# A change to a kernel

A Trainium2 kernel in Tile. Each change is traced through the code before it is run; then its result is given, and at the end why.

## The inputs

From the reference program:

~~~python
kernel_name = 'mk_decoder_postln_d1_seqx_r4_0be323'
~~~

The reference program's inputs, by name, type and shape:

~~~text
x: float32 [16, 256, 256]
ctx_1024: float32 [16, 256, 256]
L0_attn_A: float32 [256]
L0_attn_B: float32 [256, 256]
L0_attn_W: float32 [256, 256]
L0_attn_b: float32 [256]
L0_xattn_Wq: float32 [256, 256]
L0_xattn_bq: float32 [256]
L0_xattn_Wk: float32 [256, 256]
L0_xattn_bk: float32 [256]
L0_xattn_Wv: float32 [256, 256]
L0_xattn_bv: float32 [256]
L0_xattn_Wo: float32 [256, 256]
L0_xattn_bo: float32 [256]
L0_ffn_router_w1: float32 [256, 128]
L0_ffn_router_w2: float32 [128, 16]
L0_ffn_w1: float32 [16, 256, 512]
L0_ffn_w2: float32 [16, 256, 512]
L0_ffn_w3: float32 [16, 512, 256]
~~~

## The kernel

This version passes the check below. Parts that the changes do not touch are left out, as marked.

~~~python
from contextlib import ExitStack
import concourse.bass as bass
import concourse.tile as tile
from concourse import mybir
from concourse.masks import make_identity
from concourse._compat import with_exitstack
F32 = mybir.dt.float32
F32R = mybir.dt.float32r
I32 = mybir.dt.int32
U32 = mybir.dt.uint32
AF = mybir.ActivationFunctionType
ALU = mybir.AluOpType
AX = mybir.AxisListType
PSUM = bass.MemoryType.PSUM
DRAM = bass.MemoryType.DRAM
P = 128
B, S, D = 16, 256, 256
H, DK = 16, 16
WINDOW = 50
E, DFF, RH = 16, 512, 128
CAP = 64
HALF = P // E
PAIRS = B // 2
EPS = 1e-5
# ... lines 25 to 34 stand in the diff
    while live:
        for g in list(live):
            try:
                next(g)
            except StopIteration:
                live.remove(g)
def chain(*gens):
    for g in gens:
        yield from g
@with_exitstack
def decoder_layer(ctx: ExitStack, tc: tile.TileContext, a: dict, out: bass.AP):
    nc = tc.nc
    const = ctx.enter_context(tc.tile_pool(name="const", bufs=1))
    small = ctx.enter_context(tc.tile_pool(name="small", bufs=4))
    dram = ctx.enter_context(tc.tile_pool(name="dram", bufs=1, space=DRAM))
    keep = ctx.enter_context(tc.tile_pool(name="keep", bufs=1))
    ps_m = ctx.enter_context(tc.tile_pool(name="ps_m", bufs=2, space=PSUM))
# ... lines 52 to 57 stand in the diff
    ident = const.tile([P, P], F32, name="ident")
    make_identity(nc, ident)
    identr = const.tile([P, P], F32R, name="identr")
    dve.tensor_copy(identr, ident)
    neghalf = const.tile([P, 4], F32, name="neghalf")
    pool.memset(neghalf, -0.5)
    mask = const.tile([P, 164], F32, name="mask")
    pool.memset(mask, 0.0)
    for half in range(2):
        rows = mask[64 * half : 64 * half + 64]
        for sign in (1, -1):
            pool.affine_select(
                out=rows, in_=rows, pattern=[[sign, 164]], compare_op=ALU.is_ge,
# ... lines 71 to 76 stand in the diff
    idx_g = const.tile([P, E, PAIRS], I32, name="idx_g")
    wgt = const.tile([P, E, PAIRS], F32, name="wgt")
    x2d = [dram.tile([2 * S, D], F32, name=f"x2d_{j}") for j in range(PAIRS)]
    accd = [dram.tile([2 * S, D], F32, name=f"accd_{j}") for j in range(PAIRS)]
    def layernorm(dst, y, n, name, last=False):
        st = small.tile([P, n, 6], F32, tag="st", name=f"st_{name}")
        mv = small.tile([P, n, 2], F32, tag="mv", name=f"mv_{name}")
        for c in range(n):
            dve.bn_stats(st[:, c, :], y[:, c, :])
            dve.bn_aggr(mv[:, c, :], st[:, c, :])
        ve = small.tile([P, n], F32, tag="ve", name=f"ve_{name}")
        pool.tensor_scalar(ve, mv[:, :, 1], EPS, None, ALU.add)
        rstd = small.tile([P, n], F32, tag="rstd", name=f"rstd_{name}")
        pool.tensor_tensor(rstd, ve, neghalf[:, :n], ALU.pow)
        if last:
            shift = small.tile([P, n], F32, tag="shift", name=f"shift_{name}")
            dve.scalar_tensor_tensor(shift, mv[:, :, 0], -1.0, rstd, ALU.mult, ALU.mult)
        for c in range(n):
            if last:
                act.activation(
                    dst[:, c, :], y[:, c, :], AF.Identity, bias=shift[:, c : c + 1],
                    scale=rstd[:, c : c + 1],
                )
            else:
                dve.tensor_scalar(
                    dst[:, c, :], y[:, c, :], mv[:, c, 0:1], rstd[:, c : c + 1],
# ... lines 103 to 127 stand in the diff
        rope = wf.tile([P, 2, 2, DK], F32, name="rope")
        WoT = wa.tile([P, 2, 2, D], F32R, name="WoT")
# ... lines 130 to 152 stand in the diff
            for c in range(2):
                for n, src in enumerate((kS[b % 2], qS[b % 2])):
                    nc.tensor.transpose(
                        ps[:, n, c * P : (c + 1) * P],
                        src[:, c, 2 * i : 2 * i + 2].rearrange("p h t d -> p (h t d)"), identr,
# ... lines 158 to 274 stand in the diff
                for c in range(2):
                    nc.tensor.transpose(
# ... lines 277 to 282 stand in the diff
            for c in range(2):
                dve.bn_stats(st[:, c, :], y[:, c, :])
                dve.bn_aggr(mv[:, c, :], st[:, c, :])
            return mv
        def deviation(mv, name):
            ve = small.tile([P, 2], F32, tag="ve", name=f"ve_{name}")
            pool.tensor_scalar(ve, mv[:, :, 1], EPS, None, ALU.add)
            rstd = small.tile([P, 2], F32, tag="rstd", name=f"rstd_{name}")
            pool.tensor_tensor(rstd, ve, neghalf[:, :2], ALU.pow)
            return rstd
        def centred(dst, y, mv, rstd):
            for c in range(2):
                dve.tensor_scalar(
# ... lines 296 to 302 stand in the diff
            hf = DK // 2
            nv, t1v, t2v = (t.rearrange("p c (h d) -> p c h d", d=DK) for t in (n, t1, t2))
            cos = rope[:, :, 0, :].unsqueeze(2).to_broadcast([P, 2, H, DK])
            sin = rope[:, :, 1, :].unsqueeze(2).to_broadcast([P, 2, H, DK])
            eng.tensor_tensor(t1v, nv, cos, ALU.mult)
            yield
# ... lines 309 to 468 stand in the diff
            else:
# ... lines 470 to 476 stand in the diff
            idx = keep.tile([P, CAP], U32, tag="idx", name=f"idx_{half}")
            cur = lg
            for r in range(CAP // 8):
                at = slice(8 * r, 8 * r + 8)
                dve.max(out=top[:, at], in_=cur)
                dve.max_index(out=idx[:, at], in_max=top[:, at], in_values=cur)
                if r < CAP // 8 - 1:
                    rest = keep.tile([P, S], F32, tag="rest", name=f"rest_{half}_{r}", bufs=2)
                    dve.match_replace(
                        out=rest, in_to_replace=top[:, at], in_values=cur, imm_value=LOWEST
                    )
                    cur = rest
                step += 1
                yield step, LATE
            nm = small.tile([P, 1], F32, tag="rm", name=f"rm_{half}")
            dve.tensor_scalar(nm, top[:, 0:1], -1.0, None, ALU.mult)
            ex = keep.tile([P, S], F32, tag="rest", name=f"ex_{half}", bufs=2)
            total = small.tile([P, 1], F32, tag="rt", name=f"rt_{half}")
            act.activation(ex, lg, AF.Exp, bias=nm, accum_out=total)
            pt = keep.tile([P, CAP], F32, tag="pt", name=f"pt_{half}")
            act.activation(pt, top, AF.Exp, bias=nm)
            yield step + 1, LATE
            rt = small.tile([P, 1], F32, tag="rr", name=f"rr_{half}")
            dve.reciprocal(rt, total)
            dve.tensor_scalar(pt, pt, rt, None, ALU.mult)
            sm = small.tile([P, 1], F32, tag="rs", name=f"rs_{half}")
            dve.tensor_reduce(sm, pt, AX.X, ALU.add)
            dve.tensor_scalar(sm, sm, 1e-9, None, ALU.add)
            rs = small.tile([P, 1], F32, tag="ri", name=f"ri_{half}")
            dve.reciprocal(rs, sm)
            yield step + 2, LATE
            twice = keep.tile([P, 2, 2, CAP], F32, tag="twice", name=f"twice_{half}")
            for i in range(2):
                dve.tensor_copy(twice[:, 0, i, :], idx)
# ... lines 511 to 523 stand in the diff
                        dst[rows, :, js].rearrange("p e j -> p j e"), ps[rows, :, i, :],
# ... lines 525 to 591 stand in the diff
                self.gen, self.start = gen, start
                self.at = next(gen)
            def go(self, step, slot):
                while self.at == (step - self.start, slot):
                    now, self.at = self.at, next(self.gen, None)
                    if self.at is None:
# ... lines 598 to 609 stand in the diff
        def slot(step, n):
# ... lines 611 to 633 stand in the diff
    gat = ctx.enter_context(tc.tile_pool(name="gat", bufs=4))
    wpools = [ctx.enter_context(tc.tile_pool(name=f"experts{i}", bufs=1)) for i in range(3)]
    big = ctx.enter_context(tc.tile_pool(name="big", bufs=2))
    mid = ctx.enter_context(tc.tile_pool(name="mid", bufs=3))
    ps_g = ctx.enter_context(tc.tile_pool(name="ps_g", bufs=2, space=PSUM))
    ps_x = ctx.enter_context(tc.tile_pool(name="ps_x", bufs=2, space=PSUM))
    raw_of, matrices, gathered = {}, {}, {}
    def load_expert(e):
        if e >= E:
            return
        r1 = raws.tile([P, 2, DFF], F32, tag="r1", name=f"r1_{e}")
        r2 = raws.tile([P, 2, DFF], F32, tag="r2", name=f"r2_{e}")
        r3 = raws.tile([P, 4, D], F32, tag="r3", name=f"r3_{e}")
# ... lines 647 to 650 left out
    def split_expert(e):
        if e >= E:
            return
        ws = []
        for i, r in enumerate(raw_of.pop(e)):
            w = wpools[e % 3].tile([P, 2] + list(r.shape[1:]), F32R, tag=f"w{i}", name=f"w{i}_{e}")
            ws.append(w)
            for k in range(2):
                n = r.shape[1] // 2
                at = slice(k * n, (k + 1) * n)
                split(w[:, 0, at], w[:, 1, at], r[:, at], act, dve)
                yield
        matrices[e] = ws
        load_expert(e + 2)
    def gather(e, j0, nj):
        xT = big.tile([P, 2, 2, nj * P], F32R, tag="xT", name=f"xT_{e}_{j0}")
        for h in range(nj // 2):
            ps = ps_x.tile([P, 2, 2 * P], F32, tag="x", name=f"ptr_{e}_{j0}_{h}")
            for n in range(2):
                j = j0 + 2 * h + n
                xg = gat.tile([P, D], F32, tag="xg", name=f"xg_{e}_{j}")
                pool.indirect_dma_start(
                    out=xg, out_offset=None, in_=x2d[j][:, :],
                    in_offset=bass.IndirectOffsetOnAxis(ap=idx_g[:, e, j : j + 1], axis=0),
                )
                for k in range(2):
                    nc.tensor.transpose(
                        ps[:, k, n * P : (n + 1) * P], xg[:, k * P : (k + 1) * P], ident
                    )
            at = slice(2 * h * P, 2 * (h + 1) * P)
            split(xT[:, 0, :, at], xT[:, 1, :, at], ps)
            yield
        gathered[e, j0] = xT
    def outputs(e, j0, nj, w3, hT):
        for h in range(nj // 2):
            py = ps_m.tile([P, 2, D], F32, tag="m", name=f"py_{e}_{j0}_{h}")
            for n in range(2):
                at = (2 * h + n) * P
                i = 0
                for f in range(4):
                    for l, r in PASSES:
                        nc.tensor.matmul(
                            py[:, n, :], hT[:, l, f, at : at + P], w3[:, r, f, :],
# ... lines 694 to 696 left out
            for n in range(2):
                j = j0 + 2 * h + n
                y = mid.tile([P, D], F32, tag="y", name=f"y_{e}_{j}", bufs=4)
                act.activation(y, py[:, n, :], AF.Copy, scale=wgt[:, e, j : j + 1])
                pool.indirect_dma_start(
                    out=accd[j][:, :],
                    out_offset=bass.IndirectOffsetOnAxis(ap=idx_g[:, e, j : j + 1], axis=0),
                    in_=y, in_offset=None, compute_op=ALU.add,
# ... lines 705 to 709 left out
    def hidden(e, j0, nj):
        xT = gathered.pop((e, j0))
        w1, w2, w3 = matrices[e]
        cols = nj * P
        hT = big.tile([P, 2, 4, cols], F32R, tag="hT", name=f"eh_{e}_{j0}")
        for f in range(4):
            pair = []
            for w, tag in ((w1, "g"), (w2, "u")):
                ps = ps_g.tile([P, cols], F32, tag=tag, name=f"p{tag}_{e}_{j0}_{f}")
                i = 0
                for k in range(2):
                    for l, r in PASSES:
                        nc.tensor.matmul(
                            ps, w[:, l, k, f * P : (f + 1) * P], xT[:, r, k, :],
# ... lines 724 to 726 left out
                pair.append(ps)
            gate = mid.tile([P, cols], F32, tag="gate", name=f"gate_{e}_{j0}_{f}")
            act.activation(gate, pair[0], AF.Silu)
            h = mid.tile([P, cols], F32, tag="h", name=f"h_{e}_{j0}_{f}")
            dve.tensor_tensor(h, gate, pair[1], ALU.mult)
            split(hT[:, 0, f, :], hT[:, 1, f, :], h)
            yield
            if f == 1 and waiting:
                yield from waiting.pop()
        waiting.append(outputs(e, j0, nj, w3, hT))
    def finish(j):
        x3 = mid.tile([P, 4, D], F32, tag="x3", name=f"x3_{j}", bufs=4)
# ... lines 739 to 750 left out
    for n, unit in enumerate(units):
        side = []
        if n + 1 < len(units):
            side.append(gather(*units[n + 1]))
        if n == 0:
            side += [split_expert(1), routing]
        elif n % 2 and splits:
            side.append(splits.pop(0))
        run(hidden(*unit), *side)
    run(*waiting)
def _rope():
    import numpy as np
    freq = 1.0 / 10000.0 ** (np.arange(0, DK, 2, dtype=np.float32) / np.float32(DK))
    ang = np.arange(S, dtype=np.float32)[:, None] * freq.astype(np.float32)[None, :]
# ... lines 765 to 768 left out
def kernel(**inputs):
# ... lines 770 to 772 left out
    def plain(name):
        return np.ascontiguousarray(inputs[name])
    def turned(name):
        return np.ascontiguousarray(np.swapaxes(np.asarray(inputs[name]), -1, -2))
    host = {
        "x": plain("x"),
        "xT": turned("x"),
        "ctxT": turned("ctx_1024"),
        "A": plain("L0_attn_A"),
        "BT": turned("L0_attn_B"),
# ... lines 783 to 811 left out
~~~

## The check

Each version is built for the chip and then run in the instruction-level simulator with its race detector on. The run must end, and the outputs must be finite and agree with the reference within bounds. A version can fail by a data race, a semaphore race, a deadlock, NaN or inf, wrong values, a read of memory that it has not written, or a refusal by the build. The simulator fills memory that was never written with NaN and refuses most reads of bytes that still belong to an earlier tile. Tile gives a tile its slot at its first write; tiles of one tag take their slots in the order in which the code first writes them, while other ready work may be reordered; a deadlock over slots is found when the kernel is built.

## Change 1, to the kernel above

~~~diff
--- before.py
+++ after.py
@@ -25,10 +25,8 @@
 MASKED = -float(2 ** 30)
 LOWEST = -3.0e38
 HIGHEST = 3.0e38
-AHEAD = 3
+LAG = 6
 KEYS = ((0, 114), (14, 178), (78, 242), (142, 256))
-PCOL = (0, 128 + 14, 384 + 78, 640 + 14)
-PAD = 768
 PASSES = ((0, 0), (0, 1), (1, 0))
 def run(*gens):
     live = list(gens)
@@ -52,6 +50,8 @@
     act, dve, pool = nc.scalar, nc.vector, nc.gpsimd
     def copy(eng, dst, src):
         (eng.copy if eng is act else eng.tensor_copy)(dst, src)
+    def remainder(dst, src):
+        dve.tensor_tensor(dst[:, 1], src, dst[:, 0].bitcast(F32), ALU.subtract)
     def split(hi, lo, src, hi_eng=act, lo_eng=dve):
         copy(hi_eng, hi, src)
         lo_eng.tensor_tensor(lo, src, hi.bitcast(F32), ALU.subtract)
@@ -71,6 +71,7 @@
                 fill=MASKED, base=WINDOW - sign * 50, channel_multiplier=-sign,
             )
     masks = (mask[:, 50:164], mask[:, 0:164], mask[:, 0:164], mask[:, 0:114])
+    maskT = const.tile([P, 2, 192], F32R, name="maskT")
     second = const.tile([P, 1], F32, name="second")
     pool.memset(second[:CAP], 0.0)
     pool.memset(second[CAP:], float(S))
@@ -103,25 +104,24 @@
                     ALU.subtract, ALU.mult,
                 )
     with ExitStack() as actx:
-        io = actx.enter_context(tc.tile_pool(name="io", bufs=2))
-        scr = actx.enter_context(tc.tile_pool(name="scr", bufs=2))
+        io = actx.enter_context(tc.tile_pool(name="io", bufs=1))
+        scr = actx.enter_context(tc.tile_pool(name="scr", bufs=1))
         wf = actx.enter_context(tc.tile_pool(name="wf", bufs=1))
         wa = actx.enter_context(tc.tile_pool(name="wa", bufs=1))
         ring = actx.enter_context(tc.tile_pool(name="ring", bufs=2))
-        ps_s = actx.enter_context(tc.tile_pool(name="ps_s", bufs=2, space=PSUM))
-        ps_t = actx.enter_context(tc.tile_pool(name="ps_t", bufs=2, space=PSUM))
         ps_h = actx.enter_context(tc.tile_pool(name="ps_h", bufs=1, space=PSUM))
-        ps_o = actx.enter_context(tc.tile_pool(name="ps_o", bufs=1, space=PSUM))
+        ps_s = actx.enter_context(tc.tile_pool(name="ps_s", bufs=1, space=PSUM))
+        ps_x = actx.enter_context(tc.tile_pool(name="ps_x", bufs=2, space=PSUM))
+        ps_o = actx.enter_context(tc.tile_pool(name="ps_o", bufs=2, space=PSUM))
         def tiles(where, shape, dt, n, name):
             return [where.tile(shape, dt, name=f"{name}{i}") for i in range(n)]
-        def zero(t):
-            pool.memset(t.bitcast(F32) if t.dtype == F32R else t, 0.0)
+        def fill(t, eng=pool, value=0.0):
+            eng.memset(t.bitcast(F32) if t.dtype == F32R else t, value)
         def both(t):
             return t.to_broadcast([P, 2, D])
-        BT, WT, WkT, WvT = (
-            wf.tile([P, 2, D], F32, name=f"w_{n}") for n in ("BT", "WT", "WkT", "WvT")
+        BT, WT, WkT, WvT, WqT = (
+            wf.tile([P, 2, 2, D], F32R, name=f"w_{n}") for n in ("BT", "WT", "WkT", "WvT", "WqT")
         )
-        WqT = wf.tile([P, 2, 2, D], F32R, name="w_WqT")
         b_s5, bk, bq, bo = (wf.tile([P, 1, D], F32, name=n) for n in ("b_s5", "bk", "bq", "bo"))
         ab = wf.tile([P, 2], F32, name="ab")
         abc = wf.tile([P, 2, S], F32, name="abc")
@@ -130,23 +130,29 @@
         rw1 = keep.tile([P, 2, 2, RH], F32R, name="rw1")
         rw2 = keep.tile([P, 2 * P - E], F32, name="rw2")
         v_ring = tiles(wa, [P, 2, H, 2 * DK], F32, 3, "v")
-        q_ring = tiles(wa, [P, 4, 2, 64], F32R, AHEAD + 2, "qb")
-        p_ring = tiles(wa, [P, PAD], F32, 3, "p")
+        ones = wa.tile([P, 2, 2 * DK], F32, name="ones")
+        k_ring = tiles(wa, [P, 4, S], F32R, 3, "kh")
+        q_ring = tiles(wa, [P, 4, 4, 2, 64], F32R, 3, "qh")
         qS, kS = (tiles(wa, [P, 2, H, 4, DK], F32R, 2, n) for n in ("qS", "kS"))
-        loaded, ready, placed, attended, logits = {}, {}, {}, {}, {}
-        turned, score_ps, prob_ps, probs, sums = {}, {}, {}, {}, {}
+        plain = scr.tile([P, 2, 192], F32, tag="kn", name="plain_mask")
+        pool.memset(plain, 0.0)
+        for c in range(2):
+            for sign in (1, -1):
+                pool.affine_select(
+                    out=plain[:, c], in_=plain[:, c], pattern=[[sign, 192]],
+                    compare_op=ALU.is_ge, fill=MASKED, base=WINDOW - sign * 64 * c,
+                    channel_multiplier=-sign,
+                )
+        dve.tensor_copy(maskT, plain)
+        ready, attended, logits = {}, {}, {}
+        turned, row_ps, maxima_of, col_ps, probs, po_of = {}, {}, {}, {}, {}, {}
         def rows_of(name):
             return a[name].rearrange("(k p) n -> p k n", p=P)
-        def load(b):
-            if b >= B:
-                return
-            xt, xT, ct = (
-                io.tile([P, 2, D], F32, tag=n, name=f"{n}_{b}") for n in ("xt", "xT", "ct")
-            )
-            nc.sync.dma_start(xT, a["xT"][b].rearrange("(k p) s -> p k s", p=P))
-            nc.sync.dma_start(xt, a["x"][b].rearrange("(c p) d -> p c d", p=P))
-            nc.sync.dma_start(ct, a["ctxT"][b].rearrange("(k p) s -> p k s", p=P))
-            loaded[b] = (xt, xT, ct)
+        def load(name, b):
+            t = io.tile([P, 2, D], F32, tag=name, name=f"{name}_{b}")
+            src = a[name][b]
+            nc.sync.dma_start(t, src.rearrange("(k p) n -> p k n", p=P))
+            return t
         def heads(t):
             b, i = divmod(t, 8)
             ps = ps_h.tile([P, 2, S], F32R, tag="h", name=f"qk_{b}_{i}")
@@ -158,117 +164,115 @@
                     )
             turned[t] = ps
         def heads_out(t):
+            n, j = divmod(t, 4)
+            ps = turned.pop(t)
+            act.copy(k_ring[n % 3][:, j], ps[:, 0])
+            for h in range(2):
+                rows = slice(64 * h, 64 * h + 64)
+                act.copy(
+                    q_ring[n % 3][rows, j, :, h, :],
+                    ps[rows, 1].rearrange("p (w q) -> p w q", w=4),
+                )
+        def scores(t, s):
             b, i = divmod(t, 8)
-            ps = turned.pop(t)
-            kq = ring.tile([P, 2, S], F32R, tag="kq", name=f"kq_{b}_{i}", bufs=AHEAD + 2)
-            copy(dve if i % 4 == 3 else act, kq, ps)
-            qT = q_ring[t % len(q_ring)]
-            for hd in range(2):
-                rows = slice(64 * hd, 64 * hd + 64)
-                nc.sync.dma_start(
-                    qT[rows, :, hd, :].bitcast(F32),
-                    kq[rows, 1].bitcast(F32).rearrange("p (w q) -> p w q", w=4),
-                )
-            placed[t] = (qT, kq)
-        def scores(t):
+            n, j = divmod(t, 4)
+            sc = ps_s.tile([P, 2, 164], F32, tag="s", name=f"sc_{b}_{i}_{s}")
+            for w in (2 * s, 2 * s + 1):
+                k0, k1 = KEYS[w]
+                row_ps[t, w] = sc[:, w % 2, : k1 - k0]
+                nc.tensor.matmul(
+                    row_ps[t, w], q_ring[n % 3][:, j, w].rearrange("p h q -> p (h q)"),
+                    k_ring[n % 3][:, j, k0:k1], start=True, stop=True,
+                )
+        def maxima(t, s):
+            n, j = divmod(t, 4)
+            if n not in maxima_of:
+                maxima_of[n] = ring.tile([P, 4, 4], F32, tag="nm", name=f"nm_{n}")
+            for w in (2 * s, 2 * s + 1):
+                n_k = KEYS[w][1] - KEYS[w][0]
+                sn = ring.tile([P, 164], F32, tag="sn", name=f"sn_{t}_{w}", bufs=1)
+                dve.tensor_tensor_reduce(
+                    out=sn[:, :n_k], in0=row_ps.pop((t, w)), in1=masks[w], scale=-1.0,
+                    scalar=HIGHEST, op0=ALU.add, op1=ALU.min,
+                    accum_out=maxima_of[n][:, j, w : w + 1],
+                )
+        def maxima_rows(t):
+            n, j = divmod(t, 4)
+            if j < 3:
+                return
+            ps = ps_h.tile([16, P], F32, tag="h", name=f"nmT_{n}")
+            nc.tensor.transpose(ps, maxima_of.pop(n).rearrange("p j w -> p (j w)"), ident)
+            nr = ring.tile([16, 2, P], F32R, tag="nr", name=f"nr_{n}")
+            split(nr[:, 0], nr[:, 1], ps)
+            for h in range(2):
+                for part in range(2):
+                    at = 64 * h + 48 + part
+                    nc.sync.dma_start(
+                        q_ring[n % 3][at : at + 1, :, :, h, :].bitcast(F32),
+                        nr[:, part, 64 * h : 64 * h + 64].bitcast(F32),
+                    )
+        def columns(t, c):
             b, i = divmod(t, 8)
-            qT, kq = placed.pop(t)
-            for s in range(2):
-                sc = ps_s.tile([P, 2, 164], F32, tag="s", name=f"sc_{b}_{i}_{s}")
-                for j in range(2):
-                    w = 2 * s + j
-                    k0, k1 = KEYS[w]
-                    nc.tensor.matmul(
-                        sc[:, j, : k1 - k0], qT[:, w].rearrange("p h q -> p (h q)"),
-                        kq[:, 0, k0:k1], start=True, stop=True,
-                    )
-                    score_ps[t, w] = sc[:, j, : k1 - k0]
-        def exponents(t):
+            n, j = divmod(t, 4)
+            ps = ps_x.tile([P, 2, 192], F32, tag="x", name=f"st_{b}_{i}_{c}")
+            nc.tensor.matmul(
+                ps, identr, maskT[:, c : c + 1].to_broadcast([P, 2, 192]),
+                start=True, stop=False, skip_group_check=True,
+            )
+            for h in range(2):
+                rows = slice(64 * h, 64 * h + 64)
+                nc.tensor.matmul(
+                    ps[:, h], k_ring[n % 3][rows, j, c * P : (c + 1) * P],
+                    q_ring[n % 3][rows, j, c : c + 3, h, :], start=False, stop=True,
+                    skip_group_check=True,
+                )
+            col_ps[t, c] = ps
+        def exponents(t, c):
             b, i = divmod(t, 8)
-            sn = ring.tile([P, 4, 164], F32, tag="sn", name=f"sn_{b}_{i}")
-            nm = small.tile([P, 4], F32, tag="nm", name=f"nm_{b}_{i}")
-            sm = small.tile([P, 4], F32, tag="sm", name=f"sm_{b}_{i}")
-            p = p_ring[t % len(p_ring)]
-            for w in range(4):
-                n = KEYS[w][1] - KEYS[w][0]
-                dve.tensor_tensor_reduce(
-                    out=sn[:, w, :n], in0=score_ps.pop((t, w)), in1=masks[w],
-                    scale=-(DK ** -0.5), scalar=HIGHEST, op0=ALU.add, op1=ALU.min,
-                    accum_out=nm[:, w : w + 1],
-                )
-                act.activation(
-                    p[:, PCOL[w] : PCOL[w] + n], sn[:, w, :n], AF.Exp,
-                    bias=nm[:, w : w + 1], scale=-1.0, accum_out=sm[:, w : w + 1],
-                )
-            probs[t] = (p, sm)
-        def normalised(t):
-            b, i = divmod(t, 8)
-            p, sm = probs[t]
-            rc = small.tile([P, 4], F32, tag="rc", name=f"rc_{b}_{i}")
-            dve.reciprocal(rc, sm)
-            for ws, n in ((slice(1, 3), 164), (slice(0, 4, 3), 114)):
-                at, step = PCOL[ws.start], (PCOL[2] - PCOL[1], PCOL[3] - PCOL[0])[n == 114]
-                pv = bass.AP(
-                    p.tensor, p.offset + at, [list(p.ap[0]), [step, 2], [1, n]]
-                )
-                pool.tensor_tensor(
-                    pv, pv, rc[:, ws].unsqueeze(2).to_broadcast([P, 2, n]), ALU.mult
-                )
-        def transpose(t):
-            b, i = divmod(t, 8)
-            p, _ = probs.pop(t)
-            prob_ps[t] = []
-            for c, blocks in ((0, (0, 1, 3)), (1, (2, 4, 5))):
-                ps = ps_t.tile([P, 3, 2, 64], F32, tag="t", name=f"pp_{b}_{i}_{c}")
-                for n, blk in enumerate(blocks):
-                    nc.tensor.transpose(
-                        ps[:, n].rearrange("p h q -> p (h q)"), p[:, blk * P : (blk + 1) * P],
-                        ident,
-                    )
-                prob_ps[t].append(ps)
-        def transpose_out(t):
-            b, i = divmod(t, 8)
-            pT = ring.tile([P, 2, 3, 2, 64], F32, tag="pT", name=f"pT_{b}_{i}", bufs=3)
-            for c, ps in enumerate(prob_ps.pop(t)):
-                copy((act, dve)[c], pT[:, c], ps)
-            probs[t, "T"] = pT
-        def values(t):
+            if c == 0:
+                probs[t] = ring.tile([P, 2, 2, 192], F32, tag="pT", name=f"pT_{b}_{i}", bufs=3)
+            act.activation(probs[t][:, c], col_ps.pop((t, c)), AF.Exp, scale=DK ** -0.5)
+        def weighed(t, c, n):
             b, i = divmod(t, 8)
             g, j = divmod(i, 4)
-            pT = probs.pop((t, "T"))
-            v = v_ring[b % 3]
-            if j == 0:
-                sums[b, g] = ps_o.tile([P, S], F32, tag="o", name=f"po_{b}_{g}")
-            po = sums[b, g]
-            for c in range(2):
-                for hd in range(2):
-                    at = 64 * hd + 32 * (j // 2)
-                    nc.tensor.matmul(
-                        po[at : at + 32, 64 * c : 64 * c + 192], v[:, c, 2 * i + hd, :],
-                        pT[:, c, :, hd, :], start=(j % 2 == 0 and c == 0),
-                        stop=(j % 2 == 1 and c == 1), skip_group_check=True,
-                    )
+            if (b, g) not in po_of:
+                po_of[b, g] = ps_o.tile([P, 2, S], F32, tag="o", name=f"po_{b}_{g}")
+            for h in range(2):
+                at = 64 * h + 32 * (j % 2)
+                w = ones[:, j // 2] if n else v_ring[b % 3][:, c, 2 * i + h, :]
+                nc.tensor.matmul(
+                    po_of[b, g][at : at + 32, n, 64 * c : 64 * c + 192], w,
+                    probs[t][:, c, h, :], start=(j < 2 and c == 0 and n == 0),
+                    stop=(j >= 2 and c == 1), skip_group_check=True,
+                )
         def values_out(t):
             b, i = divmod(t, 8)
-            if i % 4 == 3:
-                oT = ring.tile([P, 2, S], F32R, tag="oT", name=f"oT_{b}_{i // 4}")
-                split(oT[:, 0], oT[:, 1], sums.pop((b, i // 4)))
-                attended.setdefault(b, []).append(oT)
-        def project(lhsT, w, name):
-            ps = ps_m.tile([P, 2, D], F32, tag="m", name=f"ps_{name}")
-            for c in range(2):
-                for k in range(2):
-                    nc.tensor.matmul(
-                        ps[:, c, :], lhsT[:, k, c * P : (c + 1) * P], w[:, k, :],
-                        start=(k == 0), stop=(k == 1),
-                    )
-            return ps
-        def project3(ps, lhsTs, ws):
+            g, j = divmod(i, 4)
+            if j < 3:
+                return
+            po = po_of.pop((b, g))
+            rc = ring.tile([P, S], F32, tag="rc", name=f"rc_{b}_{g}", bufs=1)
+            dve.reciprocal(rc, po[:, 1])
+            o = ring.tile([P, S], F32, tag="o", name=f"o_{b}_{g}", bufs=1)
+            dve.tensor_tensor(o, po[:, 0], rc, ALU.mult)
+            oT = ring.tile([P, 2, S], F32R, tag="oT", name=f"oT_{b}_{g}", bufs=3)
+            split(oT[:, 0], oT[:, 1], o, act, pool)
+            attended.setdefault(b, []).append(oT)
+        def project(ps, lhsTs, ws):
             n, last = 0, len(lhsTs) * len(PASSES) - 1
             for lhsT, w in zip(lhsTs, ws, strict=True):
                 for l, r in PASSES:
                     nc.tensor.matmul(ps, lhsT(l), w(r), start=(n == 0), stop=(n == last))
                     n += 1
+        def projected(src, w, name):
+            ps = ps_m.tile([P, 2, D], F32, tag="m", name=f"ps_{name}")
+            for c in range(2):
+                project(
+                    ps[:, c, :],
+                    [lambda l, k=k: src[:, l, k, c * P : (c + 1) * P] for k in range(2)],
+                    [lambda r, k=k: w[:, r, k, :] for k in range(2)],
+                )
+            return ps
         def transposed(src, name):
             ps = ps_m.tile([P, 2, S], F32, tag="m", name=f"ps_{name}")
             for k in range(2):
@@ -277,6 +281,10 @@
                         ps[:, k, c * P : (c + 1) * P], src[:, c, k * P : (k + 1) * P], ident
                     )
             return ps
+        def parts(src, tag, b, bufs=1):
+            t = scr.tile([P, 2, 2, S], F32R, tag=tag, name=f"{tag}_{b}", bufs=bufs)
+            split(t[:, 0], t[:, 1], src, act, dve if b < 1 else pool)
+            return t
         def statistics(y, name):
             st = small.tile([P, 2, 6], F32, tag="st", name=f"st_{name}")
             mv = small.tile([P, 2, 2], F32, tag="mv", name=f"mv_{name}")
@@ -296,7 +304,7 @@
                     dst[:, c, :], y[:, c, :], mv[:, c, 0:1], rstd[:, c : c + 1],
                     ALU.subtract, ALU.mult,
                 )
-        def rotation(n, r, eng, name):
+        def rotation(n, eng, name):
             t1, t2 = (
                 scr.tile([P, 2, D], F32, tag="t", name=f"t{i}_{name}", bufs=4) for i in (1, 2)
             )
@@ -309,160 +317,158 @@
             eng.tensor_tensor(t2v[:, :, :, :hf], nv[:, :, :, hf:], sin[:, :, :, :hf], ALU.mult)
             eng.tensor_tensor(t2v[:, :, :, hf:], nv[:, :, :, :hf], sin[:, :, :, hf:], ALU.mult)
             yield
-            eng.tensor_tensor(r, t1, t2, ALU.add)
-            yield
-        def parts_of(dst, src, high, rest):
-            sv = src.rearrange("p c (h d) -> p c h d", d=DK)
+            eng.tensor_tensor(t1, t1, t2, ALU.add)
+            yield t1v
+        def score_parts(dst, sv, high, rest, eng):
             for c in range(2):
                 act.copy(dst[:, c, :, high, :], sv[:, c].unsqueeze(2).to_broadcast([P, H, 2, DK]))
             yield
-            (dve if rest == 2 else pool).tensor_tensor(
+            eng.tensor_tensor(
                 dst[:, :, :, rest, :], sv, dst[:, :, :, 0, :].bitcast(F32), ALU.subtract
             )
             yield
         def front(b):
-            yield -3, LATE
-            if b > 0:
-                load(b)
-            yield 0, TENSOR
-            xt, xT, ct = loaded[b]
+            eng = dve if b < 1 else pool
+            yield -2, LATE
+            xT = load("xT", b)
+            yield 0, LATE
+            xr = parts(xT, "xr", b)
+            yield 2, TENSOR
             pu = ps_m.tile([P, 2, S], F32, tag="m", name=f"pu_{b}")
             for n in range(2):
-                for k in range(2):
-                    nc.tensor.matmul(
-                        pu[:, n, :], BT[:, k, n * P : (n + 1) * P], xT[:, k, :],
-                        start=(k == 0), stop=(k == 1),
-                    )
-            yield 0, LATE
-            xb = scr.tile([P, 2, D], F32, tag="xb", name=f"xb_{b}")
-            pool.tensor_tensor(xb, xt, both(b_s5), ALU.add)
-            yield 1, FIRST
+                project(
+                    pu[:, n, :],
+                    [lambda l, k=k: BT[:, l, k, n * P : (n + 1) * P] for k in range(2)],
+                    [lambda r, k=k: xr[:, r, k, :] for k in range(2)],
+                )
+            yield 3, LATE
+            xt = load("x", b)
             hT = scr.tile([P, 2, S], F32, tag="hT", name=f"hT_{b}")
             for n in range(2):
                 dve.tensor_tensor_scan(
                     hT[:, n, :], abc[:, n, :], pu[:, n, :], 0.0, ALU.mult, ALU.add
                 )
-            yield 2, TENSOR
-            py = project(hT, WT, f"y_{b}")
-            yield 3, FIRST
-            x1 = scr.tile([P, 2, D], F32, tag="y", name=f"y_{b}")
+            yield 4, LATE
+            hr = parts(hT, "hr", b)
+            yield 5, LATE
+            xb = scr.tile([P, 2, D], F32, tag="xb", name=f"xb_{b}")
+            pool.tensor_tensor(xb, xt, both(b_s5), ALU.add)
+            yield 6, TENSOR
+            py = projected(hr, WT, f"y_{b}")
+            yield 7, FIRST
+            x1 = scr.tile([P, 2, D], F32, tag="y", name=f"y_{b}", bufs=2)
             dve.tensor_tensor(x1, py, xb, ALU.add)
-            yield 3, LATE
+            yield 7, LATE
             mv = statistics(x1, f"a{b}")
-            yield 4, LATE
+            yield 8, LATE
             rstd = deviation(mv, f"a{b}")
-            yield 5, LATE
+            yield 9, LATE
             centred(x1, x1, mv, rstd)
-            yield 6, TENSOR
+            yield 10, TENSOR
             ps = transposed(x1, f"x1T_{b}")
-            yield 6, LATE
-            x1b = ring.tile([P, 2, D], F32, tag="x1b", name=f"x1b_{b}", bufs=4)
+            yield 11, FIRST
+            x1T = scr.tile([P, 2, 2, S], F32R, tag="x1T", name=f"x1T_{b}")
+            act.copy(x1T[:, 0], ps)
+            yield 11, LATE
+            remainder(x1T, ps)
+            yield 13, TENSOR
+            pq = projected(x1T, WqT, f"q_{b}")
+            yield 14, FIRST
+            qn = scr.tile([P, 2, D], F32, tag="qn", name=f"qn_{b}")
+            dve.tensor_tensor(qn, pq, both(bq), ALU.add)
+            yield 15, LATE
+            rot = rotation(qn, eng, f"q_{b}")
+            next(rot)
+            yield 16, LATE
+            next(rot)
+            yield 17, LATE
+            qr = next(rot)
+            yield 18, LATE
+            x1b = ring.tile([P, 2, D], F32, tag="x1b", name=f"x1b_{b}", bufs=3)
             pool.tensor_tensor(x1b, x1, both(bo), ALU.add)
             ready[b] = x1b
-            yield 7, FIRST
-            x1T = scr.tile([P, 2, 2, S], F32R, tag="x1T", name=f"x1T_{b}", bufs=1)
-            split(x1T[:, 0], x1T[:, 1], ps)
-            yield 9, TENSOR
-            pq = ps_m.tile([P, 2, D], F32, tag="m", name=f"pq_{b}")
-            for c in range(2):
-                project3(
-                    pq[:, c, :],
-                    [lambda l, k=k: x1T[:, l, k, c * P : (c + 1) * P] for k in range(2)],
-                    [lambda r, k=k: WqT[:, r, k, :] for k in range(2)],
-                )
-            yield 10, FIRST
-            qn = scr.tile([P, 2, D], F32, tag="n", name=f"qn_{b}")
-            dve.tensor_tensor(qn, pq, both(bq), ALU.add)
-            yield 11, LATE
-            qr = scr.tile([P, 2, D], F32, tag="qr", name=f"qr_{b}", bufs=1)
-            rot = rotation(qn, qr, dve if b == 0 else pool, f"q_{b}")
-            next(rot)
-            next(rot)
-            yield 12, LATE
-            next(rot)
-            yield 13, LATE
-            out = parts_of(qS[b % 2], qr, slice(0, 2), 2)
+            out = score_parts(qS[b % 2], qr, slice(0, 2), 2, eng)
             next(out)
-            yield 14, LATE
+            yield 19, LATE
             next(out)
         def front_context(b):
-            yield 3, TENSOR
-            xt, xT, ct = loaded.pop(b)
-            pk = project(ct, WkT, f"k_{b}")
-            yield 4, FIRST
-            kn = scr.tile([P, 2, D], F32, tag="n", name=f"kn_{b}")
+            eng = dve if b < 1 else pool
+            yield 3, LATE
+            ct = load("ctxT", b)
+            yield 5, LATE
+            cr = parts(ct, "cr", b, 2)
+            yield 7, TENSOR
+            pk = projected(cr, WkT, f"k_{b}")
+            yield 8, FIRST
+            kn = scr.tile([P, 2, D], F32, tag="kn", name=f"kn_{b}")
             dve.tensor_tensor(kn, pk, both(bk), ALU.add)
-            yield 5, TENSOR
-            pv = project(ct, WvT, f"v_{b}")
-            yield 5, LATE
-            kr = scr.tile([P, 2, D], F32, tag="kr", name=f"kr_{b}", bufs=1)
-            rot = rotation(kn, kr, dve if b == 0 else pool, f"k_{b}")
+            yield 13, LATE
+            rot = rotation(kn, eng, f"k_{b}")
             next(rot)
-            yield 6, FIRST
-            v = v_ring[b % 3]
-            for pos in range(2):
-                for c in range(2):
-                    dst = v[:, c].rearrange("p (j s h) d -> p j s h d", s=2, h=2)
-                    src = pv[:, c].rearrange("p (j s h d) -> p j s h d", s=2, h=2, d=DK)
-                    copy(
-                        (act, dve)[pos], dst[:, :, pos, :, pos * DK : pos * DK + DK],
-                        src[:, :, pos],
-                    )
-            yield 6, LATE
+            yield 14, LATE
             next(rot)
-            yield 7, LATE
-            next(rot)
-            yield 8, LATE
-            out = parts_of(kS[b % 2], kr, slice(0, 3, 2), 1)
+            yield 15, LATE
+            kr = next(rot)
+            yield 16, LATE
+            out = score_parts(kS[b % 2], kr, slice(0, 3, 2), 1, eng)
             next(out)
-            yield 9, LATE
+            yield 17, TENSOR
+            pv = projected(cr, WvT, f"v_{b}")
+            yield 17, LATE
             next(out)
+            yield 18, FIRST
+            v = v_ring[b % 3].rearrange("p c (g s r) d -> p (c g) s r d", g=2, s=2)
+            src = pv.rearrange("p c (g s r d) -> p (c g) s r d", g=2, s=2, d=DK)
+            for s in range(2):
+                act.copy(v[:, :, s, :, s * DK : s * DK + DK], src[:, :, s])
         def back(b):
-            yield 12, TENSOR
+            yield 18, TENSOR
             outs, x1b = attended.pop(b), ready.pop(b)
             pz = ps_m.tile([P, 2, D], F32, tag="m", name=f"pz_{b}")
             for c in range(2):
-                project3(
+                project(
                     pz[:, c, :],
                     [lambda l, g=g: outs[g][:, l, c * P : (c + 1) * P] for g in range(2)],
                     [lambda r, g=g: WoT[:, r, g, :] for g in range(2)],
                 )
-            yield 13, FIRST
+            yield 19, FIRST
             x2 = keep.tile([P, 2, D], F32, tag="x2", name=f"x2_{b}", bufs=2)
             dve.tensor_tensor(x2, pz, x1b, ALU.add)
-            yield 13, LATE
+            yield 19, LATE
             mv = statistics(x2, f"b{b}")
-            yield 14, LATE
+            yield 20, LATE
             rstd = deviation(mv, f"b{b}")
-            yield 15, LATE
+            yield 21, LATE
             centred(x2, x2, mv, rstd)
-            yield 16, TENSOR
+            yield 22, TENSOR
             ps = transposed(x2, f"x2T_{b}")
-            yield 16, LATE
+            yield 22, LATE
             rows = slice((b % 2) * S, (b % 2 + 1) * S)
             for dst in (x2d, accd):
                 nc.sync.dma_start(dst[b // 2][rows, :].rearrange("(c p) d -> p c d", p=P), x2)
-            yield 17, FIRST
+            yield 23, FIRST
             x2T = keep.tile([P, 2, 2, S], F32R, tag="x2T", name=f"x2T_{b}")
-            split(x2T[:, 0], x2T[:, 1], ps)
-            yield 18, TENSOR
+            act.copy(x2T[:, 0], ps)
+            yield 23, LATE
+            remainder(x2T, ps)
+            yield 24, TENSOR
             pr = ps_m.tile([P, S], F32, tag="m", name=f"pr_{b}")
-            project3(
+            project(
                 pr, [lambda l, k=k: rw1[:, l, k, :] for k in range(2)],
                 [lambda r, k=k: x2T[:, r, k, :] for k in range(2)],
             )
-            yield 19, FIRST
+            yield 25, FIRST
             th = keep.tile([P, S], F32, tag="th", name=f"th_{b}")
             act.activation(th, pr, AF.Tanh, scale=0.5)
-            yield 19, LATE
+            yield 25, LATE
             rh = keep.tile([P, S], F32, tag="rh", name=f"rh_{b}")
             dve.scalar_tensor_tensor(rh, th, 1.0, pr, ALU.add, ALU.mult)
-            yield 21, TENSOR
+            yield 27, TENSOR
             i = b % HALF
             at = P - E - E * i
             pl = ps_m.tile([P, S], F32, tag="m", name=f"pl_{b}")
             nc.tensor.matmul(pl, rw2[:, at : at + P], rh, start=True, stop=True)
-            yield 22, FIRST
+            yield 28, FIRST
             if i == 0:
                 logits[b // HALF] = keep.tile([P, S], F32, tag="lg", name=f"lg_{b}", bufs=2)
                 dve.tensor_scalar(logits[b // HALF], pl, 0.5, None, ALU.mult)
@@ -470,7 +476,7 @@
                 lg = logits[b // HALF]
                 dve.scalar_tensor_tensor(lg, pl, 0.5, lg, ALU.mult, ALU.add)
         def route(half):
-            step = 23
+            step = 29
             yield step, LATE
             lg = logits.pop(half)
             top = keep.tile([P, CAP], F32, tag="top", name=f"top_{half}")
@@ -511,13 +517,13 @@
                 dve.tensor_scalar(twice[:, 1, i, :], pt, rs, None, ALU.mult)
             js = slice(half * HALF // 2, (half + 1) * HALF // 2)
             for n, dst in ((0, idx_g), (1, wgt)):
-                yield step + 3 + 2 * n, TENSOR
+                yield step + 5 + 4 * n, TENSOR
                 ps = ps_m.tile([P, HALF // 2, 2, E], F32, tag="m", name=f"pi_{half}_{n}")
                 nc.tensor.transpose(
                     ps.rearrange("p j i e -> p (j i e)"),
                     twice[:, n].rearrange("p i c -> p (i c)"), ident,
                 )
-                yield step + 4 + 2 * n, FIRST
+                yield step + 6 + 4 * n, FIRST
                 for i in range(2):
                     rows = slice(CAP * i, CAP * i + CAP)
                     dve.tensor_scalar(
@@ -525,67 +531,72 @@
                         second[rows] if n == 0 else 0.0, None, ALU.add,
                     )
         def prepare():
-            yield 0, FIRST
-            xt, xT, ct = (
-                io.tile([P, 2, D], F32, tag=n, name=f"{n}_0") for n in ("xt", "xT", "ct")
-            )
-            nc.sync.dma_start(xT, a["xT"][0].rearrange("(k p) s -> p k s", p=P))
-            nc.scalar.dma_start(BT, rows_of("BT"))
+            yield -2, LATE
+            def raw(name, queue, like=None):
+                t = scr.tile([P, 2, RH if name == "rw1" else D], F32, tag="t",
+                             name=f"raw_{name}", bufs=4)
+                queue.dma_start(t, rows_of(name))
+                return t
+            raw_B = raw("BT", nc.scalar)
             nc.scalar.dma_start(ab, a["A"].rearrange("(k p) -> p k", p=P))
-            nc.sync.dma_start(xt, a["x"][0].rearrange("(c p) d -> p c d", p=P))
-            nc.scalar.dma_start(WT, rows_of("WT"))
-            nc.sync.dma_start(b_s5[:, 0, :], a["b"].partition_broadcast(P))
-            nc.sync.dma_start(ct, a["ctxT"][0].rearrange("(k p) s -> p k s", p=P))
-            loaded[0] = (xt, xT, ct)
-            nc.scalar.dma_start(WkT, rows_of("WkT"))
-            load(1)
-            dve.tensor_copy(abc, ab.unsqueeze(2).to_broadcast([P, 2, S]))
+            raw_W = raw("WT", nc.scalar)
+            nc.scalar.dma_start(b_s5[:, 0, :], a["b"].partition_broadcast(P))
+            raw_k = raw("WkT", nc.scalar)
             nc.scalar.dma_start(bk[:, 0, :], a["bk"].partition_broadcast(P))
             nc.scalar.dma_start(rope, a["rope"].rearrange("(c p) t d -> p c t d", p=P))
-            raw_q = scr.tile([P, 2, D], F32, tag="t", name="raw_q", bufs=4)
-            nc.sync.dma_start(raw_q, rows_of("WqT"))
-            nc.scalar.dma_start(WvT, rows_of("WvT"))
+            dve.tensor_copy(abc, ab.unsqueeze(2).to_broadcast([P, 2, S]))
+            split(BT[:, 0], BT[:, 1], raw_B)
+            yield 1, LATE
+            raw_q = raw("WqT", nc.sync)
             nc.scalar.dma_start(bq[:, 0, :], a["bq"].partition_broadcast(P))
+            split(WT[:, 0], WT[:, 1], raw_W)
+            yield 2, LATE
+            raw_v = raw("WvT", nc.sync)
+            split(WkT[:, 0], WkT[:, 1], raw_k)
+            fill(q_ring[0])
+            yield 3, LATE
             nc.scalar.dma_start(bo[:, 0, :], a["bo"].partition_broadcast(P))
             bvT = small.tile([P, 2], F32, tag="bvT", name="bvT", bufs=1)
             nc.scalar.dma_start(bvT, a["bv"].rearrange("(k p) -> p k", p=P))
-            raw_o = scr.tile([P, 2, D], F32, tag="t", name="raw_o", bufs=4)
-            nc.sync.dma_start(raw_o, rows_of("WoT"))
+            raw_o = raw("WoT", nc.sync)
+            split(WqT[:, 0], WqT[:, 1], raw_q)
+            for t in qS:
+                fill(t[:, :, :, 3, :])
+            for t in kS:
+                fill(t[:, :, :, 3, :], value=1.0)
+            yield 4, LATE
             raw_t = scr.tile([P, 2, D], F32, tag="t", name="raw_t", bufs=4)
-            src = a["WoT"].rearrange("(g j hd d) n -> j hd d g n", g=2, j=4, hd=2)
+            src = a["WoT"].rearrange("(g s r hd d) n -> r s hd d g n", g=2, s=2, r=2, hd=2)
             for hd in range(2):
-                for j in range(4):
-                    at = 64 * hd + 16 * j
-                    nc.sync.dma_start(raw_t[at : at + 16], src[j, hd])
-            raw_r = scr.tile([P, 2, RH], F32, tag="t", name="raw_r", bufs=4)
-            nc.sync.dma_start(raw_r, rows_of("rw1"))
-            yield 1, LATE
-            zero(q_ring[0])
-            zero(q_ring[1])
-            yield 2, LATE
-            split(WqT[:, 0], WqT[:, 1], raw_q)
-            for t in qS + kS:
-                zero(t[:, :, :, 3, :])
-            bvb = scr.tile([P, 2, P], F32, tag="n", name="bvb")
+                for r in range(2):
+                    for s in range(2):
+                        at = 64 * hd + 32 * r + 16 * s
+                        nc.sync.dma_start(raw_t[at : at + 16], src[r, s, hd])
+            split(WvT[:, 0], WvT[:, 1], raw_v)
+            fill(q_ring[1])
+            yield 5, LATE
+            raw_r = raw("rw1", nc.sync)
+            bvb = scr.tile([P, 2, P], F32, tag="qn", name="bvb")
             dve.tensor_copy(bvb, bvT.unsqueeze(2).to_broadcast([P, 2, P]))
-            yield 3, TENSOR
+            yield 6, TENSOR
             pb = ps_m.tile([P, D], F32, tag="m", name="pb")
             for k in range(2):
                 nc.tensor.matmul(pb, bvb[:, k, :], raw_o[:, k, :], start=(k == 0), stop=(k == 1))
-            yield 4, FIRST
+            yield 7, FIRST
             dve.tensor_tensor(bo[:, 0, :], pb, bo[:, 0, :], ALU.add)
-            yield 4, LATE
-            for t in v_ring[:2] + p_ring[:1]:
-                zero(t)
-            dve.memset(rw2, 0.0)
+            yield 7, LATE
+            for t in v_ring:
+                fill(t)
+            fill(ones)
+            for s in range(2):
+                fill(ones[:, s, s * DK : s * DK + DK], value=1.0)
+            fill(rw2)
             nc.sync.dma_start(rw2[:, P - E : P], a["rw2"])
-            yield 7, LATE
-            for t in q_ring[2:] + p_ring[1:]:
-                zero(t)
+            fill(q_ring[2])
+            yield 8, LATE
             split(WoT[:, 0], WoT[:, 1], raw_t)
-            yield 8, LATE
+            yield 9, LATE
             split(rw1[:, 0], rw1[:, 1], raw_r)
-            zero(v_ring[2])
         FIRST, TENSOR, LATE = range(3)
         class Side:
             def __init__(self, gen, start):
@@ -598,12 +609,13 @@
                         return False
                     assert self.at > now
                 return True
-        start = [8 * b - 18 for b in range(B)]
-        start[1] = start[0] + 2
-        T = start[0] - 3
+        start = [8 * b - 22 for b in range(B)]
+        context_start = list(start)
+        start[1] = start[0] + 4
+        T = start[0] - 2
         sides = [Side(prepare(), start[0])]
         for b in range(B):
-            sides += [Side(front(b), start[b]), Side(front_context(b), start[b])]
+            sides += [Side(front(b), start[b]), Side(front_context(b), context_start[b])]
             sides.append(Side(back(b), 8 * b))
             if b % HALF == HALF - 1 and b < B - 1:
                 sides.append(Side(route(b // HALF), 8 * b))
@@ -611,23 +623,26 @@
             for s in list(sides):
                 if not s.go(step, n):
                     sides.remove(s)
-        def at(fn, t):
+        def at(fn, t, *args):
             if 0 <= t < 8 * B:
-                fn(t)
+                fn(t, *args)
         with tc.manual_schedule():
             while sides:
                 slot(T, FIRST)
-                at(values_out, T - 4)
-                at(normalised, T - 1)
-                at(transpose, T - 2)
-                at(values, T - 3)
-                slot(T, TENSOR)
-                at(heads_out, T + AHEAD - 1)
-                at(exponents, T)
-                at(transpose_out, T - 2)
+                at(values_out, T - LAG - 3)
+                at(heads_out, T + 2)
+                for c in range(2):
+                    at(scores, T, c)
+                    at(maxima, T, c)
+                    at(weighed, T - LAG - 1, c, 0)
+                    at(weighed, T - LAG - 2, c, 1)
+                    at(columns, T - LAG, c)
+                    at(exponents, T - LAG, c)
+                    if c == 0:
+                        slot(T, TENSOR)
                 slot(T, LATE)
-                at(heads, T + AHEAD)
-                at(scores, T + 1)
+                at(maxima_rows, T - 1)
+                at(heads, T + 3)
                 T += 1
         routing = route(1)
     raws = ctx.enter_context(tc.tile_pool(name="raws", bufs=2))
~~~

### Trace

1. Hunks in order.
- Constants: `LAG = 6` replaces `AHEAD`, `PCOL`, `PAD`.
- `remainder`: VectorE subtract.
- `maskT` [P,2,192] F32R.
- Pools: `io` and `scr` go to bufs=1. PSUM holds `ps_h` 1, `ps_s` 1, `ps_x` 2, `ps_o` 2. Weights become hi/lo.
- `ones`, `k_ring`, `q_ring` (3 each), `plain` (tag kn), per-name `load`.
- Attention rewritten: `heads_out`, `scores`, `maxima`, `maxima_rows`, `columns`, `exponents`, `weighed`, `values_out`.
- `parts`, in-place `rotation`, `score_parts`; `front`, `front_context`, `back` retimed.
- `route` shifted; `prepare` stages weights in tag t and fills `kS` slot 3 with 1.0.
- New starts and main loop.

2. PSUM space. Tag m 2048 B ×2, h 2048 ×1, s 1312 ×1, x 1536 ×2, o 2048 ×2. That is 2+1+1+2+2 = 8 banks, exactly the chip's eight.

3. SBUF space, bytes per partition, padded to 32.
- const 4320; wf 26912; io 6144; keep 19136; small 1568.
- wa: 4096+12288+256+12288+24576+32768 = 86272.
- scr: kn, hT, xb, qn 2048 each; xr, hr, x1T, y 4096 each; cr, t 8192 each: 40960.
- ring: nm 128, sn 672, nr 2048, pT 9216, rc 1024, o 1024, oT 6144, x1b 6144: 26400.

The total is 211712. The Trainium skill, "SBUF — State Buffer", gives about 208 KiB usable, 212992 B. It fits by 1280 B, against an approximate limit.

4. Score layout. The transpose of `(h t d)` puts rows at 64h+16t+d, so t=3 is rows 48..63: zero for q, 1.0 for k, filled at prepare step 3. `heads_out` copies all 64 rows of head h into slot h, which resets old maxima to zero before `scores`. The off-diagonal slots keep the zeros of `fill(q_ring[...])` from steps 2, 4 and 7. `op1=ALU.min` with `scale=-1.0` yields −max. The transpose gives [(j w), (h q)], and the DMA moves 16×64 values into `[at : at + 1, :, :, h, :]`, 4×4×64, in the same order. Rows 48 and 49 times ones subtract the maximum. The arithmetic holds.

5. `maskT`. Key is 128c+p, query is 64c+i. The two selects keep 50−64c−p+i ≥ 0 and 50+64c+p−i ≥ 0, which is |query−key| ≤ 50. For c=0, queries 0..191 cover the needed 0..177. For c=1, queries 64..255 cover 78..255. `dve.tensor_copy(maskT, plain)` writes it before any read.

6. Ring timing. Group n is written from T=4n−2, gets its maxima at T=4n+4, and is read by `columns` at T=4n+6..4n+9. Group n+3 first writes at 4n+10, one step clear. `pT` is written at t+6 and read through t+8; t+3 writes at t+9. Tag h runs `heads_out`, `nmT`, `heads` in turn on one slot. `qS` is finished at 8b−3 LATE, just ahead of `heads(8b)`. `v` is written at 8b−4, and sequence b−3 last read it at 8b−10. `x1b` lives from 8b−4 to 8b+19 and b+3 writes at 8b+20. `oT` is complete at 8b+16, before `back` at 8b+18.

7. `weighed` flags. For j=0: `start` at c=0, n=0 clears the bank's bits in quadrants 0 and 2. Then c=1 adds on columns 64..191 and overwrites 192..255. The n=1 matmuls one step later find clear bits at c=0 and overwrite; at c=1 they add on columns 64..191 and overwrite 192..255, as for n=0. For j=1, `start` touches only quadrants 1 and 3. For j=2 and j=3 everything accumulates. Head 8g+4s+2r+h lands at partition 64h+32r+16s, matching `at = 64 * hd + 32 * r + 16 * s` for `WoT`. Every `po[:, 1]` sum contains the key that attains the row maximum, whose exponential after the subtraction is about 1, so the reciprocal is finite. These matmuls are column tiles with full K.

8. Tag m, two slots. Steady state modulo 8, tiles live at TENSOR: step 0 py, pr; 1 pr, pk; 2 pz and possibly pi; 3 pv, pl; 4 pu, x1T; 5 pu, x1T; 6 x2T and possibly pi; 7 x2T, pq. That never exceeds two. At T=−16, `pb`, `ps_y_0` and `pu_1` make three. Is that a cycle? `pu_1` waits for `dve.tensor_tensor(bo[:, 0, :], pb, ...)` at −15 FIRST, which needs the `pb` matmuls, issued before `pu_1`, and the DMA into `bo` of prepare step 3. The VectorE reader of `pu_1` comes at −15 LATE. This is a stall without a cycle. How `manual_schedule` treats such a wait is not printed.

9. Tag t, four slots, in steps from start[0]: raw_v 2→4, raw_o 3→6, raw_t 4→8, raw_r 5→9; k0 t1 13→17, t2 14→15; q0 t1 15→19, t2 16→17. At most three are live. The single-slot tags xT, xr, x, hT, hr, xb, x1T and qn are each read within two steps, and sequence 1 trails by four. `kn` lives 8→14 with the next at 16.

10. Engine legality. GpSimd gets `src` from `io`, `hT` or `o`, all SBUF. Each VectorE instruction has one PSUM input at most. The mask matmul writes 384 columns, under 512.

11. `columns`. The tile `ps = ps_x.tile([P, 2, 192], ...)` is 1536 B, one bank. After the mask matmul come two matmuls back to back:
`rows = slice(64 * h, 64 * h + 64)`, writing `ps[:, h]` from `k_ring[n % 3][rows, ...]` and `q_ring[n % 3][rows, ...]`.
For h=0 the operands start at partition 0 with K=64; for h=1 they start at partition 64. These are two different row tiles. Both outputs span partitions 0..127, at bytes 0..767 and 768..1535 of the same bank, so all four quadrants are shared. Does anything order them? The Trainium skill, "PSUM — Partial Sum Buffer", states that different row tiles cannot access one bank at the same time, that software must synchronise them, and that two such writes into one bank and quadrant raised the collision error, for four or more columns; here there are 192. Matmuls start and end in program order, but row tiles overlap in flight, so queue order does not separate them. Tile gives two TensorE instructions queue order only. No wait or other instruction stands between the two. The removed `scores` and `values` used all 128 rows, so this pairing is new. It first occurs in `columns(0, 0)` at T=6 and repeats for every t and c.

12. Weighing. Layout, masks, flags and ring timing close on printed lines. The three-tile moment at T=−16 and the 1280 B margin are possible build-time trouble, neither shown to fail. The row-tile pair in step 11 is present on every schedule and has no closing line. The version is expected to build and then fail on a PSUM bank conflict at the first `columns` call.

Verdict before the run: it fails with a data race (chance of passing: 25 in 100).

### Result

The version failed with a data race.

~~~text
PsumBankConflict: PSUM bank conflict (core 0): PE WRITE(st_0_0_0_802) and the earlier PE WRITE(st_0_0_0_802) both use PSUM bank 4, partitions 0-31, and nothing orders them: the earlier instruction is PE instruction #247 and engine PE is only synchronized with PE instructions through #239. PSUM collision: two Tensor Engine matmuls from different row tiles (stationary operands at SBUF partitions 0 and 64, tiling mode 64x128) write the same PSUM bank quadrant (partitions 0-127 and 0-127) without ordering. The PE array runs different row tiles of one tiling mode concurrently; on trn2 this is NRT error 1004 (PSUM_COLLISION) at 4 or more fp32 columns per matmul and silently wrong sums at 1-2 columns.
Prior Instruction I-804 :  PE Matmult wait:S[DMAHW1_49]>=80 out=[dt.float32@st_0_0_0_802_set:[[384, 128], [1, 192]]] in=[dt.float32r@qh0_163_set:[[2048, 64], [128, 3], [1, 64]], dt.float32r@kh0_160_set:[[1024, 64], [1, 128]]] start_tensor_calc=False stop_tensor_calc=True tile_size=(64, 128) tile_position=(0, 0)  update:S[PE_49]++1
Current Instruction I-805 :  PE Matmult wait:S[DMAHW3_49]>=80 out=[dt.float32@st_0_0_0_802_set+192:[[384, 128], [1, 192]]] in=[dt.float32r@qh0_163_set+131136:[[2048, 64], [128, 3], [1, 64]], dt.float32r@kh0_160_set+65536:[[1024, 64], [1, 128]]] start_tensor_calc=False stop_tensor_calc=True tile_size=(64, 128) tile_position=(64, 0)  update:S[PE_49]++1
~~~

## Trying a fix

Step 11 found it: I-804 and I-805 are the `columns` matmuls for h=0 and h=1, at tile positions (0, 0) and (64, 0), both writing `st_0_0_0_802` in bank 4. Full-height operands remove the row tiles, and `q_ring` holds zeros in the other head's rows, so the products stay the same.

~~~diff
--- before.py
+++ after.py
@@ -221,8 +221,7 @@
             )
             for h in range(2):
-                rows = slice(64 * h, 64 * h + 64)
                 nc.tensor.matmul(
-                    ps[:, h], k_ring[n % 3][rows, j, c * P : (c + 1) * P],
-                    q_ring[n % 3][rows, j, c : c + 3, h, :], start=False, stop=True,
+                    ps[:, h], k_ring[n % 3][:, j, c * P : (c + 1) * P],
+                    q_ring[n % 3][:, j, c : c + 3, h, :], start=False, stop=True,
                     skip_group_check=True,
                 )
~~~

Both matmuls now contract over 128 partitions, like the mask matmul, so queue order suffices. The 64 added rows multiply finite keys by the zeros of `fill(q_ring[...])`, which `heads_out` and the maxima DMAs never overwrite in the off-diagonal slots. Space and flags are unchanged. The build already passed, so slots and memory hold. The remaining risk is a fault later than `columns(0, 0)`, in the weighing, the layout or the numerical bounds. Chance of passing: 83 in 100.

The patched version passed the check.

The run confirms that full-height operands remove the conflict and that the outputs stay within bounds; the patched version was not run on a chip. The patch cures the fault, because no row tiles of different start remain in `columns`. In return, half of each contraction now multiplies zeros. The printed code shows no other place to mend.

## Why change 1 failed

The deciding rule is that different row tiles of one tiling mode must not write one PSUM bank quadrant at the same time, and software has to order them. It comes from the Trainium skill, "PSUM — Partial Sum Buffer", and the checker's message states the same.

A run of the failing version on a chip would be expected to fail too: the checker's message gives error 1004 at four or more fp32 columns per matmul, and each of these writes 192 (not run on a chip).

The trace in hindsight. Step 11 decided it, naming the pair, the shared bank and the first call. One clause there is false: "No wait or other instruction stands between the two". I-805 carries `wait:S[DMAHW3_49]>=80`, a DMA wait that does not order it after I-804, so the finding holds. The SBUF total of 211712 B and the eight banks recount correctly; the `small` figure of 1568 B likely assumed n=4 in the left-out lines of `finish`. The results settle both open doubts for the build: the space fits, and the three tag-m tiles at T=−16 caused no deadlock. The trace named no second fault, and the patched version showed none. Step 4 had already established the zeros in the off-diagonal slots on which the patch relies.

To carry over. When a change introduces matmuls whose operands start at different partitions with fewer than 128 rows, check whether two row tiles write the same PSUM bank with overlapping quadrants, and whether a wait orders the second after the first. Disjoint columns and queue order on TensorE do not separate them.
